# A change to a kernel

A Trainium2 kernel in raw Bass for eight cores. Each change is traced through the code before it is run; then its result is given, and at the end why.

## The inputs

From the reference program:

~~~python
kernel_name = 'mk_seq_preln_d1_jaxref_1024_600205'
def setup_inputs(seed: int = 0):
    np.random.seed(seed)
    _w = jnp.asarray
    def _L0_attn_setup():
        import jax, jax.numpy as jnp
        import numpy as np
        MAX_DISTANCE = 10
        BIAS_SCALE = 0.01
        def distance_bias(seq_len, dtype):
            pos = jnp.arange(seq_len, dtype=dtype)
            d = jnp.abs(pos[None, :] - pos[:, None])
            return jnp.clip(d, 0, MAX_DISTANCE) * BIAS_SCALE
        key = jax.random.key(seed)
        k1, k2 = jax.random.split(key)
        B, S, D_IN, D_OUT = (4, 2048, 1024, 1024)
        x = jax.random.normal(k1, (B, S, D_IN), dtype=jnp.float32)
        W = jax.random.normal(k2, (D_OUT, D_IN), dtype=jnp.float32) * (1.0 / np.sqrt(D_IN))
        b = jnp.zeros((D_OUT,), dtype=jnp.float32)
        return {'x': x, 'W': W, 'b': b}
    _L0_attn_in = _L0_attn_setup()
    def _L0_ffn_setup():
        import jax, jax.numpy as jnp
        import numpy as np
        EPS = 1e-05
        @jax.custom_vjp
        def ste_quantize(w):
            scale = jnp.maximum(jnp.mean(jnp.abs(w)), EPS)
            return jnp.clip(jnp.round(w / scale), -1.0, 1.0)
        def _ste_fwd(w):
            return (ste_quantize(w), None)
        def _ste_bwd(_, g):
            return (g,)
        ste_quantize.defvjp(_ste_fwd, _ste_bwd)
        key = jax.random.key(seed)
        k1, k2 = jax.random.split(key)
        x = jax.random.normal(k1, (8, 8192, 1024), dtype=jnp.float32)
        weight = jax.random.normal(k2, (1024, 1024), dtype=jnp.float32) * 0.02
        return {'x': x, 'weight': weight}
    _L0_ffn_in = _L0_ffn_setup()
    _d = {
        "L0_attn_x": _L0_attn_in["x"],
        "L0_attn_W": _L0_attn_in["W"],
        "L0_attn_b": _L0_attn_in["b"],
        "L0_ffn_weight": _L0_ffn_in["weight"],
    }
    _x0 = _d["L0_attn_x"]
    _d["L0_attn_x"] = jax.random.normal(jax.random.fold_in(jax.random.key(seed), 1), (8, 4096, 1024), dtype=_x0.dtype)
    del _x0
    return _d
~~~

## The kernel

This version passes the check below. Parts that the changes do not touch are left out, as marked.

~~~python
import contextlib
import numpy as np
import concourse.bass as bass
import concourse.mybir as mybir
from concourse.bass_utils import run_bass_kernel_spmd
F32 = mybir.dt.float32
BF16 = mybir.dt.bfloat16
AF = mybir.ActivationFunctionType
ALU = mybir.AluOpType
AXX = mybir.AxisListType.X
P = 128
D = 1024
NH = D // P
S = 4096
NST = S // P
NCH = S // 512
EPS = 1e-5
MAXD = 10
BSCALE = 0.01
BWID = P + MAXD - 1
EPITCH = S + P
KiB = 1024
ARENA = 16512
ARENA_END = 229344
class Queue:
    def __init__(self, name, sem, chained):
        self.name = name
        self.sem = sem
        self.chained = chained
        self.n = 0
        self.ops = []
    def op(self, fn, *waits):
        self.n += 1
        self.ops.append((fn, waits, (self.sem, self.n), 1, None))
        return (self.sem, self.n)
    def dma(self, slot, fn, *waits):
        slot.v += 16
        self.ops.append((fn, waits, (slot.sem, slot.v), 16, None))
        return (slot.sem, slot.v)
    def last(self):
        return (self.sem, self.n)
    def emit(self, eng):
        seen = {}
        done = 0
        def wait(tok):
            sem, v = tok
            if v <= 0 or seen.get(sem.name, 0) >= v:
                return
            seen[sem.name] = v
            eng.wait_ge(sem, v)
        for fn, waits, post, amt, _ in self.ops:
            for tok in waits:
                if tok is not None:
                    wait(tok)
            if self.chained and amt == 1 and done:
                wait((self.sem, done))
            inst = fn(eng, wait)
            inst.then_inc(post[0], amt)
            if amt == 1:
                done = post[1]
class Slot:
    def __init__(self, sem):
        self.sem = sem
        self.v = 0
def build_nc():
    nc = bass.Bass("TRN2", target_bir_lowering=False,
                   detect_race_conditions=False)
    x_d = nc.dram_tensor("x", [S, D], F32, kind="ExternalInput").ap()
    wt_d = nc.dram_tensor("wt", [NH, P, D], F32, kind="ExternalInput").ap()
    b_d = nc.dram_tensor("b", [D], F32, kind="ExternalInput").ap()
    ft_d = nc.dram_tensor("ft", [D, D], F32, kind="ExternalInput").ap()
    out_d = nc.dram_tensor("out", [S, D], F32, kind="ExternalOutput").ap()
    wq_d = nc.dram_tensor("wqscr", [D, D], BF16, kind="Internal").ap()
    es_d = nc.dram_tensor("escr", [S, EPITCH], F32, kind="Internal").ap()
    with contextlib.ExitStack() as ctx:
        bank = [ctx.enter_context(nc.psum_tensor(f"pb{i}", [P, 512], F32))
                for i in range(6)]
        tbank = [ctx.enter_context(nc.psum_tensor(f"pt{i}", [P, 1024], BF16))
                 for i in range(2)]
        nviews = [0]
        def at(off, cols, dt, tag):
            nviews[0] += 1
            h = nc.alloc_sbuf_tensor_at(f"{tag}_{nviews[0]}", [P, cols], dt,
                                        offset=ARENA + off)
            size = cols * (4 if dt == F32 else 2)
            assert ARENA + off + size <= ARENA_END, (tag, off, size)
            return h[:, :]
        R_FT = 0
        R_F = 64 * KiB
        R_WT = 128 * KiB
        R_CM = 144 * KiB
        R_LN = 160 * KiB
        R_ER = 176 * KiB
        R_XB = 184 * KiB
        R_PT0 = 196 * KiB
        R_MISC = 204 * KiB
# ... lines 97 to 100 left out
        WT = at(R_WT, NH * D, BF16, "WT")
        cmax = at(R_CM, S, F32, "cmax")
        lnb = [at(R_LN + i * 2 * KiB, D, BF16, f"lnb{i}") for i in range(2)]
        ln1T = [at(R_PT0, NH * 512, BF16, "ln1Ta"),
                at(R_LN + 4 * KiB, NH * 512, BF16, "ln1Tb")]
        NER = 4
# ... lines 107 to 132 left out
        def misc(cols, dt, tag):
            o = (mo[0] + 31) // 32 * 32
            mo[0] = o + cols * (4 if dt == F32 else 2)
            return at(o, cols, dt, tag)
        idb = misc(P, BF16, "idb")
        idf = misc(P, F32, "idf")
        band = misc(BWID, F32, "band")
        tmp = misc(P, F32, "tmp")
        rm = misc(NST * 9, F32, "rm")
        negm = misc(NST, F32, "negm")
        lrow = misc(NST, F32, "lrow")
        b_sb = misc(NH, F32, "bsb")
        st = misc(64, F32, "st")
        def col(c, n=1):
            return st[:, c:c + n]
        BST, MV, STD, RSTD = 0, 24, 28, 30
        EPSC, ZERO, ONE2 = 32, 33, 34
        SCALE, HTH, NHTH, TOT = 36, 37, 38, 39
        RL, ABS8, ROWB, L31 = 40, 44, 52, 56
        def mksem(name):
            return ctx.enter_context(nc.semaphore(name))
        PE = Queue("tensor", mksem("pe"), False)
        DVE = Queue("vector", mksem("dve"), True)
        ACT = Queue("scalar", mksem("act"), True)
        POOL = Queue("gpsimd", mksem("pool"), True)
        SP = Queue("sync", mksem("sp"), False)
        sl_x = [Slot(mksem(f"dx{i}")) for i in range(8)]
        sl_w = [Slot(mksem(f"dw{i}")) for i in range(NH)]
        sl_b = Slot(mksem("db"))
        sl_e = [Slot(mksem(f"de{i}")) for i in range(NER)]
        sl_ekeep = [Slot(mksem(f"df{i}")) for i in range(16)]
        sl_row = [Slot(mksem(f"dr{i}")) for i in range(3)]
        sl_col = [Slot(mksem(f"dc{i}")) for i in range(3)]
        sl_res = [Slot(mksem(f"ds{i}")) for i in range(2)]
        sl_xt = [Slot(mksem(f"dk{i}")) for i in range(2)]
        sl_ft = [Slot(mksem(f"dh{i}")) for i in range(NCH)]
        sl_p31 = [Slot(mksem(f"dz{i}")) for i in range(4)]
        sl_pt = [Slot(mksem(f"dt{i}")) for i in range(2)]
        sl_lt = Slot(mksem("dl"))
        sl_o = Slot(mksem("do"))
        sl_o2 = [Slot(mksem(f"dp{i}")) for i in range(2)]
        POOL.op(lambda e, w: e.iota(
            tmp[:, :], [[1, P]], channel_multiplier=0,
            allow_small_or_imprecise_dtypes=True))
# ... lines 177 to 190 left out
        t_const = DVE.op(lambda e, w: e.memset(col(ONE2, 2), 1.0))
# ... lines 192 to 194 left out
        def emit_band():
            DVE.op(lambda e, w: e.tensor_scalar(
                band[:, :], band[:, :], col(ROWB), -float(MAXD - 1),
                ALU.subtract, ALU.add))
            DVE.op(lambda e, w: e.tensor_scalar(
                fband2[:, :], band[:, :], -1.0, float(MAXD),
                ALU.mult, ALU.add))
            DVE.op(lambda e, w: e.tensor_scalar_add(
                band[:, :], band[:, :], float(MAXD)))
            DVE.op(lambda e, w: e.tensor_tensor(
                band[:, :], band[:, :], fband2[:, :], ALU.min))
            return DVE.op(lambda e, w: e.tensor_scalar(
                band[:, :], band[:, :], 0.0, -BSCALE, ALU.max, ALU.mult))
        fband2 = at(R_ER, BWID, F32, "band2")
        def warm(n):
            def t_warm(e, w):
                inst = None
                for _ in range(n):
                    inst = e.matmul(bank[0][:, 0:P], idf[:, :], idf[:, :],
                                    start=True, stop=True)
                return inst
            PE.op(t_warm, t_idf)
        warm(20)
        tfree = [None, None]
        tcount = [0]
        def tpack(srcs, waits, evac_q, dst, dst3, evac_waits):
            i = tcount[0] % 2
            tcount[0] += 1
            tb = tbank[i]
            def pe(e, w):
                inst = None
                for k, s_ in enumerate(srcs):
                    inst = e.transpose(tb[:, k * P:(k + 1) * P], s_, idb[:, :])
                return inst
            tp = PE.op(pe, tfree[i], t_idb, *waits)
            src = tb[:, 0:len(srcs) * P]
            if dst3:
# ... lines 232 to 235 left out
            else:
                ev = ACT.op(lambda e, w: e.copy(dst, src), tp, *evac_waits)
            tfree[i] = ev
            return tp, ev
        def tdma(slot, dst, src, *waits):
            return SP.dma(slot, lambda e, w: e.dma_start_transpose(
                dst, src), *waits)
        x_tok = {}
        apply_tok = {}
        xtr_tok = {}
        ln1T_tok = {}
        rstd_tok = {}
        fproj_pe = {}
        def xbuf(s):
            return xe[s - 4] if 4 <= s < 8 else xb[s % 4]
        def x_load(s):
            w = apply_tok.get(s - 8 if s < 12 else s - 4)
            k = s if s < 8 else s % 4
            x_tok[s] = SP.dma(sl_x[k], lambda e, w_: e.dma_start(
                xbuf(s)[:, :], x_d[s * P:(s + 1) * P, :]), w)
        def ln_moments(src, k, *waits):
            b0 = BST + 12 * k
            DVE.op(lambda e, w: e.bn_stats(col(b0, 6), src[:, 0:512]), *waits)
            DVE.op(lambda e, w: e.bn_stats(col(b0 + 6, 6), src[:, 512:1024]))
            return DVE.op(lambda e, w: e.bn_aggr(col(MV + 2 * k, 2),
                                                 col(b0, 12)))
        def ln_rstd(k, t):
            ACT.op(lambda e, w: e.activation(
                col(STD + k), col(MV + 2 * k + 1), AF.Ln, bias=col(EPSC),
                scale=1.0), t, t_const)
            return ACT.op(lambda e, w: e.activation(
                col(RSTD + k), col(STD + k), AF.Exp, bias=col(ZERO),
                scale=-0.5))
        mom_tok = {}
        def ln_stats(s):
            mom_tok[s] = ln_moments(xbuf(s), s % 2, x_tok[s])
        def ln_rs(s):
            rstd_tok[s] = ln_rstd(s % 2, mom_tok[s])
        def ln_apply(s):
            k = s % 2
            apply_tok[s] = DVE.op(lambda e, w: e.tensor_scalar(
                lnb[k][:, :], xbuf(s)[:, :], col(MV + 2 * k),
                col(RSTD + k), ALU.subtract, ALU.mult),
                rstd_tok[s], xtr_tok.get(s - 2))
            if s < 4:
                x_load(s + 8)
            elif 8 <= s < NST - 4:
                x_load(s + 4)
        def xtrans(s, q=None):
            k, pos = s % 2, s % 4
            dst = ln1T[s // 4 % 2].rearrange("p (c x) -> p c x", c=NH)[
                :, :, pos * P:(pos + 1) * P]
            if s >= 8:
                xtr_tok[s] = ln1T_tok[s] = tdma(
                    sl_xt[k], dst, lnb[k][:, :], apply_tok[s],
                    fproj_pe[s // 4 - 2])
                return
            srcs = [lnb[k][:, j * P:(j + 1) * P] for j in range(NH)]
            xtr_tok[s], ln1T_tok[s] = tpack(
                srcs, [apply_tok[s]], q or ACT, dst, True,
                [fproj_pe.get(s // 4 - 2)])
        cast_tok = {}
        fT_tok = {}
        fbank_free = [None, None]
        def w_load(h):
            sl_w[h].tok = SP.dma(sl_w[h], lambda e, w: e.dma_start(
                wst[h][:, :], wt_d[h]))
        def w_cast(h):
            if h in (0, 2):
                cast_tok[h] = ACT.op(lambda e, w: e.copy(
                    WT[:, h * D:(h + 1) * D], wst[h][:, :]), sl_w[h].tok)
                return
            cast_tok[h] = POOL.op(lambda e, w: e.tensor_copy(
                WT[:, h * D:(h + 1) * D], wst[h][:, :]), sl_w[h].tok)
        fcount = [0]
        def fproj(c, h, u=None):
            b = fcount[0] % 2
            fcount[0] += 1
            bk = bank[4 + b]
            r0, n = (0, 512) if u is None else (256 * u, 256)
            def pe(e, w):
                inst = None
                for dc in range(NH):
                    inst = e.matmul(
                        bk[:, 0:n], WT[:, h * D + dc * P:h * D + (dc + 1) * P],
                        ln1T[c % 2][:, dc * 512 + r0:dc * 512 + r0 + n],
                        start=(dc == 0), stop=(dc == NH - 1))
                return inst
            tp = PE.op(pe, fbank_free[b], cast_tok[h],
                       *[ln1T_tok[4 * c + i]
                         for i in range(r0 // P, (r0 + n) // P)])
            fproj_pe[c] = tp
            base = h * S + c * 512 + r0
            fbank_free[b] = ACT.op(lambda e, w: e.activation(
                fT[:, base:base + n], bk[:, 0:n], AF.Identity,
                bias=b_sb[:, h:h + 1], scale=1.0), tp, t_b)
            for v in ((0, 1) if u is None else (u,)):
                fT_tok[(c, h, v)] = fbank_free[b]
        f_tok = {}
        def ftrans(c, h):
            dst = f_sb[:, 4 * c * D:4 * (c + 1) * D].rearrange(
                "p (s x) -> p s x", s=4)[:, :, h * P:(h + 1) * P]
            src = fT[:, h * S + c * 512:h * S + (c + 1) * 512]
            free = []
            for s in range(4 * c, 4 * c + 4):
                if s == 12:
                    free.append(ab_tok[NH - 1])
                if s >= 16:
                    free.append(q_tok[(s - 16) // 2])
                if s in wqb_strip:
                    free.append(wqst_tok[wqb_strip.index(s)])
            if c == NCH - 1:
                free += [pT_tok[(NST - 1, g)] for g in range(4)]
            t = tdma(sl_ft[c], dst, src, fT_tok[(c, NH - 1, 0)],
                     fT_tok[(c, NH - 1, 1)], *free)
            for s in range(4 * c, 4 * c + 4):
                f_tok[s] = t
        ecount = [0]
        ebank_free = [None] * 4
        er_count = [0]
        er_free = [(None, None)] * NER
        store_toks = {}
        nq_of = {}
        e_last_dve = {}
        e_last_pe = [None]
        fT_free = []
        def egroup(I, q, late=None):
            hi = I - 4 * q
            lo = max(0, hi - 3)
            n = (hi - lo + 1) * P
            c0 = lo * P
            i = ecount[0] % 4
            ecount[0] += 1
            bk = bank[i]
            def pe(e, w):
                inst = None
                for h in range(NH):
                    w(fT_tok[(I // 4, h, I % 4 // 2)])
                    inst = e.matmul(
                        bk[:, 0:n], fT[:, h * S + I * P:h * S + (I + 1) * P],
                        fT[:, h * S + c0:h * S + c0 + n],
                        start=(h == 0), stop=(h == NH - 1))
                return inst
            tp = PE.op(pe, ebank_free[i])
            e_last_pe[0] = tp
            if I >= NST - 2:
                dst = eB[NST - 1 - I][:, c0:c0 + n]
                slot = sl_ekeep[8 * (NST - 1 - I) + q]
                free = (fproj_pe[NCH - 1], None)
                r = None
            else:
                r = er_count[0] % NER
                er_count[0] += 1
                dst = ering[r][:, 0:n]
                slot = sl_e[r]
                free = er_free[r]
            if late is not None:
                late.append(lambda: egroup_out(
                    I, q, i, r, n, c0, dst, slot, free, tp))
            else:
                egroup_out(I, q, i, r, n, c0, dst, slot, free, tp)
        def egroup_out(I, q, i, r, n, c0, dst, slot, free, tp):
            bk = bank[i]
            ta = ACT.op(lambda e, w: e.copy(dst, bk[:, 0:n]), tp, *free)
            ebank_free[i] = ta
            ready = ta
            if q == 0:
                bw = min(n, BWID)
                ready = DVE.op(lambda e, w: e.tensor_tensor(
                    dst[:, n - bw:n], dst[:, n - bw:n],
                    band[:, BWID - bw:BWID], ALU.add), ta)
            tm = DVE.op(lambda e, w: e.reduce_max(
                rm[:, I * 9 + q:I * 9 + q + 1], dst, AXX), ta)
            m = n - P if q == 0 else n
            if m:
                tm = DVE.op(lambda e, w: e.tensor_tensor(
                    cmax[:, c0:c0 + m], cmax[:, c0:c0 + m], dst[:, 0:m],
                    ALU.max), t_cm0)
            ts = (ACT if q else SP).dma(slot, lambda e, w: e.dma_start(
                es_d[I * P:(I + 1) * P, c0:c0 + n], dst), ready)
            store_toks.setdefault(I, []).append(ts)
            if I < NST - 2:
                er_free[r] = (ts, tm)
            nq_of[I] = q + 1
            e_last_dve[I] = tm
        def nq(I):
            return (I + 4) // 4
        MB, MC = bank[4], bank[5]
        negm_tok = {}
        mb_tok = {}
        mb_free = [None]
        mc_free = [None]
        def mfin_col(I, *waits):
            q = nq_of[I]
            k = q + (1 if I < NST - 1 else 0)
            if I < NST - 1:
                t = PE.op(lambda e, w: e.transpose(
                    MC[:, 0:P], cmax[:, I * P:(I + 1) * P], idf[:, :]),
                    mc_free[0], *waits)
                mc_free[0] = DVE.op(lambda e, w: e.reduce_max(
                    rm[:, I * 9 + q:I * 9 + q + 1], MC[:, 0:P], AXX), t)
            negm_tok[I] = DVE.op(lambda e, w: e.reduce_max(
                negm[:, I:I + 1], rm[:, I * 9:I * 9 + k], AXX, negate=True))
        tmp_free = [None]
        tmp_tok = {}
        def mfin_tmp(I):
            tmp_tok[I] = DVE.op(lambda e, w: e.tensor_scalar(
                tmp[:, :], idf[:, :], 0.0, negm[:, I:I + 1], ALU.mult,
                ALU.add), tmp_free[0])
        def mfin_row(I):
            t = tmp_tok[I]
            mb_tok[I] = tmp_free[0] = PE.op(lambda e, w: e.transpose(
                MB[:, 0:P], tmp[:, :], idf[:, :]), t, mb_free[0])
        row_tok = {}
        col_tok = {}
        exp_tok = {}
        expc_tok = {}
# ... lines 453 to 456 left out
        def eslot(I):
            return (NST - 1 - I) % 3
        def loadE(I):
            k = eslot(I)
            if I == NST - 3:
                free = [*fT_free]
            elif I == NST - 4:
                free = [exp_tok[NST - 1], sub_tok[NST - 2]] + store_toks[
                    NST - 1]
            elif I == NST - 5:
                free = [exp_tok[I + 3], expc_tok[I + 3]] + store_toks[NST - 2]
            else:
                free = [exp_tok[I + 3], expc_tok[I + 3]]
            n = (I + 1) * P
            stored = store_toks[I] if I >= NST - 4 else []
            q = SP if I >= NST - 4 else ACT
            row_tok[I] = q.dma(sl_row[k], lambda e, w: e.dma_start(
                eB[k][:, 0:n], es_d[I * P:(I + 1) * P, 0:n]),
                *free, *stored)
            below = []
            if I >= NST - 5:
                for J in range(I + 1, NST):
                    below += store_toks[J]
            col_tok[I] = q.dma(sl_col[k], lambda e, w: e.dma_start(
                eB[k][:, n:S].rearrange("p (j x) -> p j x", x=P),
                es_d[(I + 1) * P:S, I * P:(I + 1) * P].rearrange(
                    "(j p) x -> p j x", p=P)), *free, *below)
        def sub(I):
            n = NST - 1 - I
            dst = eB[eslot(I)][:, (I + 1) * P:S]
            src = dst
            if I == NST - 2:
                src = eB[0][:, I * P:(I + 1) * P]
            dst = dst.rearrange("p (j x) -> p j x", x=P)
            src = src.rearrange("p (j x) -> p j x", x=P)
            mbv = MB[:, 0:P].unsqueeze(1).broadcast_to([P, n, P])
            sub_tok[I] = mb_free[0] = DVE.op(lambda e, w: e.tensor_tensor(
                dst, src, mbv, ALU.add), col_tok.get(I), mb_tok[I])
        def prow(I):
            return p31 if I == NST - 1 else p_sb
        def exp_row(I):
            n = (I + 1) * P
            src = eB[eslot(I)][:, 0:n]
            exp_tok[I] = ACT.op(lambda e, w: e.activation(
                p_sb[:, 0:n], src, AF.Exp, bias=negm[:, I:I + 1],
                scale=1.0, accum_out=lrow[:, I:I + 1]),
                negm_tok[I], row_tok.get(I), ptr_tok.get(I + 1),
                *fT_free)
        def exp_row31(g):
            c = slice(g * D, (g + 1) * D)
            exp_tok[NST - 1] = exp_tok[(NST - 1, g)] = ACT.op(
                lambda e, w: e.activation(
                    p31[:, c], eB[0][:, c], AF.Exp,
                    bias=negm[:, NST - 1:NST], scale=1.0,
                    accum_out=col(L31 + g)), negm_tok[NST - 1])
        def exp_col(I):
            if I == NST - 1:
                return
            n = (I + 1) * P
            k = eslot(I)
            expc_tok[I] = ACT.op(lambda e, w: e.activation(
                pT[I % 2][:, n:S], eB[k][:, n:S], AF.Exp, bias=col(ZERO),
                scale=1.0), sub_tok[I], av_pe.get(I + 2), *fT_free)
        def npack(I):
            return (I + 8) // 8
        def ptrans31(g):
            c = slice(g * D, (g + 1) * D)
            pT_tok[(31, g)] = tdma(
                sl_p31[g], pT[1][:, c].rearrange("p (c x) -> p c x", x=P),
                p31[:, c], exp_tok[(31, g)])
        def ptrans(I):
            n = (I + 1) * P
            ptr_tok[I] = tdma(
                sl_pt[I % 2], pT[I % 2][:, 0:n].rearrange(
                    "p (c x) -> p c x", x=P),
                p_sb[:, 0:n], exp_tok[I], av_pe.get(I + 2))
            for g in range(npack(I)):
                pT_tok[(I, g)] = ptr_tok[I]
# ... lines 535 to 565 left out
        def lmm(I):
            if I == NST - 1:
                return
            l_pe[I] = acc_free[0] = PE.op(lambda e, w: e.matmul(
                MC[:, 256:258], acc[:, 0:P], col(ONE2, 2), start=True,
                stop=True), csum_tok[I], mc_free[0])
        def rl(I):
            k = RL + I % 2
            if I == NST - 1:
                DVE.op(lambda e, w: e.reduce_sum(
                    col(k), col(L31, 4), AXX), exp_tok[I])
                rl_tok[I] = DVE.op(lambda e, w: e.reciprocal(col(k), col(k)))
                return
            mc_free[0] = DVE.op(lambda e, w: e.tensor_tensor(
                col(k), MC[:, 256:257], lrow[:, I:I + 1], ALU.add),
                l_pe[I], exp_tok[I])
            rl_tok[I] = DVE.op(lambda e, w: e.reciprocal(col(k), col(k)))
        out1_tok = {}
        res_tok = {}
        def res_load(I):
            free = [out1_tok.get((I + 2, 1)), *fT_free]
            res_tok[I] = SP.dma(sl_res[I % 2], lambda e, w: e.dma_start(
                xres[I % 2][:, :], x_d[I * P:(I + 1) * P, :]), *free)
        def av(I, nb, j0, j1):
            order = list(range(I + 1, NST)) + list(range(0, I + 1))
            def pe(e, w):
                inst = None
                for pos in range(j0, j1):
                    j = order[pos]
                    if j > I:
                        w(expc_tok[I])
                    else:
                        w(pT_tok[(I, j // 8)])
                    w(f_tok[j])
                    inst = e.matmul(
                        bank[nb][:, :], pT[I % 2][:, j * P:(j + 1) * P],
                        f_sb[:, j * D + nb * 512:j * D + (nb + 1) * 512],
                        start=(pos == 0), stop=(pos == NST - 1))
                return inst
            waits = []
            if j0 == 0:
                waits = [out1_tok.get((I + 1, nb)), ebank_free[nb]]
            av_pe[I] = PE.op(pe, *waits)
        def out1_half(I, nb):
            s0 = nb * 512
            out1_tok[(I, nb)] = DVE.op(lambda e, w: e.scalar_tensor_tensor(
                out1[I % 2][:, s0:s0 + 512], bank[nb][:, :],
                col(RL + I % 2), xres[I % 2][:, s0:s0 + 512],
                ALU.mult, ALU.add), av_pe[I], res_tok[I], rl_tok[I],
                *[t for r in er_free for t in r])
        ln2_rstd = {}
# ... lines 617 to 620 left out
        fin_tok = {}
        o_tok = {}
        ln2_mom = {}
        def ln2_moments(I):
            ln2_mom[I] = ln_moments(out1[I % 2], I % 2)
        def ln2_apply(I):
            k = I % 2
            ln2_rstd[I] = ln_rstd(k, ln2_mom[I])
            ln2_tok[I] = DVE.op(lambda e, w: e.tensor_scalar(
                ln2[:, :], out1[k][:, :], col(MV + 2 * k), col(RSTD + k),
                ALU.subtract, ALU.mult), ln2_rstd[I], ln2T_rd.get(I + 1))
        def ln2_trans(I):
            ln2T_rd[I] = ln2T_tok[I] = tdma(
                sl_lt, ln2T.rearrange("p (c x) -> p c x", x=P), ln2[:, :],
                ln2_tok[I], ffn_pe.get(I + 1))
        wq_tok = [None]
        def ffn(I):
            for nb in range(2):
                bk = bank[2 + nb]
                def pe(e, w, nb=nb, bk=bk):
                    inst = None
                    for c in range(NH):
                        inst = e.matmul(
                            bk[:, :], ln2T[:, c * P:(c + 1) * P],
                            wqT[:, c * D + nb * 512:c * D + (nb + 1) * 512],
                            start=(c == 0), stop=(c == NH - 1))
                    return inst
                ffn_pe[I] = PE.op(pe, ln2T_tok[I], wq_tok[0],
                                  ebank_free[2 + nb], fin_tok.get((I + 1, nb)))
                ffn_pe[(I, nb)] = ffn_pe[I]
        def final(I):
            for nb in range(2):
                s0 = nb * 512
                fin_tok[(I, nb)] = DVE.op(
                    lambda e, w, s0=s0, nb=nb: e.scalar_tensor_tensor(
                        outb[:, s0:s0 + 512], bank[2 + nb][:, :], col(SCALE),
                        out1[I % 2][:, s0:s0 + 512], ALU.mult, ALU.add),
                    ffn_pe[(I, nb)], o_tok.get(I + 1))
            o_tok[I] = SP.dma(sl_o, lambda e, w: e.dma_start(
                out_d[I * P:(I + 1) * P, :], outb[:, :]), fin_tok[(I, 1)])
        def ln2_stats0(nb):
            src = out1[0][:, nb * 512:(nb + 1) * 512]
            DVE.op(lambda e, w: e.bn_stats(col(BST + 6 * nb, 6), src))
        def tail():
# ... lines 665 to 680 left out
            for nb in range(2):
                def pe(e, w, nb=nb):
                    inst = None
                    for c in range(NH):
                        w(ev[c // 4])
                        inst = e.matmul(
                            bank[4 + nb][:, :], ln2T0[:, c * P:(c + 1) * P],
                            wqT[:, c * D + nb * 512:c * D + (nb + 1) * 512],
                            start=(c == 0), stop=(c == NH - 1))
                    return inst
                tp = PE.op(pe, mb_free[0], mc_free[0])
                cs = slice(nb * 512, nb * 512 + 512)
                t = DVE.op(lambda e, w, cs=cs, nb=nb: e.scalar_tensor_tensor(
                    xres[1][:, cs], bank[4 + nb][:, :], col(SCALE),
                    out1[0][:, cs], ALU.mult, ALU.add), tp)
                SP.dma(sl_o2[nb], lambda e, w, cs=cs: e.dma_start(
                    out_d[0:P, cs], xres[1][:, cs]), t)
        ft_tok = {}
# ... lines 699 to 701 left out
        def ft_load(c):
            ft_tok[c] = SP.dma(sl_w[c], lambda e, w: e.dma_start(
                wst[c][:, :], ft_d[c * P:(c + 1) * P, :]), cast_tok[c])
        def absum(c):
            ab_tok[c] = ACT.op(lambda e, w: e.activation(
                absj[:, :], wst[c][:, :], AF.Abs, bias=col(ZERO), scale=1.0,
                accum_out=col(ABS8 + c)), ft_tok[c], apply_tok[7])
        def scale_prep():
            DVE.op(lambda e, w: e.reduce_sum(col(TOT), col(ABS8, 8), AXX),
                   ab_tok[7])
            t = DVE.op(lambda e, w: e.tensor_scalar(
                tmp[:, :], idf[:, :], 0.0, col(TOT), ALU.mult, ALU.add))
            i = ecount[0] % 4
            ecount[0] += 1
            bk = bank[i]
            tp = PE.op(lambda e, w: e.matmul(
                bk[:, 0:2], tmp[:, :], col(ONE2, 2), start=True,
                stop=True), t, ebank_free[i])
            tmp_free[0] = tp
            ebank_free[i] = DVE.op(lambda e, w: e.tensor_scalar(
                col(SCALE), bk[:, 0:1], 1.0 / (D * D), EPS, ALU.mult,
                ALU.max), tp)
            DVE.op(lambda e, w: e.tensor_scalar_mul(
                col(HTH), col(SCALE), 0.5))
            return DVE.op(lambda e, w: e.tensor_scalar_mul(
                col(NHTH), col(SCALE), -0.5))
        def quant(c):
            dst = wqb[c]
            DVE.op(lambda e, w: e.tensor_scalar(
                dst[:, :], wst[c][:, :], col(NHTH), None, ALU.is_lt),
                ft_tok[c])
            q_tok[c] = DVE.op(lambda e, w: e.scalar_tensor_tensor(
                dst[:, :], wst[c][:, :], col(HTH), dst[:, :], ALU.is_gt,
                ALU.subtract))
            wqst_tok[c] = SP.dma(sl_w[c], lambda e, w: e.dma_start(
                wq_d[c * P:(c + 1) * P, :], dst[:, :]), q_tok[c])
        def wq_load():
            wq_tok[0] = SP.dma(sl_w[0], lambda e, w: e.dma_start(
                wqT.rearrange("p (c x) -> p c x", c=NH),
                wq_d.rearrange("(c p) x -> p c x", p=P)),
                *fT_free, *[wqst_tok[c] for c in range(NH)])
        for s in range(4):
            x_load(s)
        for h in range(NH):
# ... lines 746 to 748 left out
        for h in (1, 3, 4, 5, 6, 7):
            w_cast(h)
        def ln_done(k, q=None):
            ln_apply(k)
            xtrans(k, q)
# ... lines 754 to 761 left out
        w_cast(0)
        ln_done(1)
        warm(4)
        ln_stats(3)
        ln_rs(3)
        fproj(0, 0, 0)
        ln_done(2, DVE)
        w_cast(2)
        fproj(0, 1, 0)
        fproj(0, 2, 0)
        ln_done(3, DVE)
        for u, h in ((0, 3), (1, 0), (1, 1), (0, 4), (1, 2), (0, 5), (1, 3),
                     (0, 6), (1, 4), (1, 5), (0, 7), (1, 6), (1, 7)):
            fproj(0, h, u)
        emit_band()
        late = []
        ln_stats(4)
        ln_rs(4)
        ln_stats(5)
        ln_rs(5)
        egroup(0, 0, late)
        egroup(1, 0, late)
        ln_done(4)
        ln_stats(6)
        ln_rs(6)
        egroup(2, 0, late)
        ln_done(5)
        ln_stats(7)
        ln_rs(7)
        egroup(3, 0, late)
        for fn in late[:2]:
            fn()
        fproj(1, 0, 0)
        ln_done(6)
        for fn in late[2:]:
            fn()
        fproj(1, 1, 0)
        fproj(1, 2, 0)
        ln_done(7)
        for h in range(3, NH):
            fproj(1, h, 0)
            if h < 7:
                fproj(1, h - 3, 1)
            ftrans(0, h - 3)
        for h in range(4, NH):
            fproj(1, h, 1)
            if h > 4:
                ftrans(0, h)
        def tile_tasks(s):
            return [lambda: ln_stats(s), lambda: ln_rs(s),
                    lambda: ln_apply(s), lambda: xtrans(s)]
        def stage(c):
            todo = {}
            def at_slot(i, fn):
                todo.setdefault(i, []).append(fn)
            es = [(I, q) for I in range(4 * c, 4 * c + 4)
                  for q in range(nq(I))]
            if c == NCH - 1:
                es = [(I, q) for I in (31, 30, 29, 28) for q in range(nq(I))]
            items = [lambda I=I, q=q: egroup(I, q) for I, q in es]
            if c + 1 < NCH:
                step = len(items) / NH
                for h in range(NH - 1, -1, -1):
                    items.insert(int(h * step + step / 2),
                                 lambda h=h: fproj(c + 1, h))
            n = len(items)
            if c + 2 < NCH:
                for k in range(4):
                    for i, fn in enumerate(tile_tasks(4 * c + 8 + k)):
                        at_slot(k * n // 4 + i, fn)
            if c == 1:
                for k in range(NH):
                    at_slot(2 * k, lambda k=k: ft_load(k))
            if c == 2:
                for k in range(NH):
                    at_slot(1 + 2 * k, lambda k=k: absum(k))
                at_slot(n - 1, scale_prep)
            for c_, i, k in ((3, 1, 0), (3, 4, 1), (3, 13, 2), (3, 19, 3),
                             (4, 4, 4), (4, 18, 5), (5, 4, 6), (5, 20, 7)):
                if c == c_:
                    at_slot(i, lambda k=k: quant(k))
            if c < NCH - 1:
                for h in range(NH):
                    at_slot(n * (h + 2) // 11 + 1, lambda h=h: ftrans(c, h))
            else:
                at_slot(9, lambda: mfin_col(31))
                for g in range(4):
                    at_slot(9 + 3 * g, lambda g=g: exp_row31(g))
                    at_slot(9 + 3 * g, lambda g=g: ptrans31(g))
                at_slot(18, lambda: (mfin_col(30, e_last_dve[30]),
                                     mfin_tmp(30)))
                at_slot(20, lambda: mfin_row(30))
                at_slot(20, lambda: sub(30))
                for h in range(NH):
                    at_slot(22 + h, lambda h=h: ftrans(c, h))
            for i, item in enumerate(items):
                item()
                for fn in todo.pop(i, []):
                    fn()
            assert not todo, todo
        for k in range(4):
            for fn in tile_tasks(8 + k):
                fn()
        for c in range(1, NCH):
            stage(c)
        fT_free += [e_last_pe[0]] + [f_tok[4 * c] for c in range(NCH)]
        res_load(31)
        loadE(29)
        rl(31)
        exp_col(30)
        exp_row(30)
        ptrans(30)
        wq_load()
        loadE(28)
        last_cm = e_last_dve[28]
        for I in range(NST - 1, -1, -1):
            nx, nn, pv = I - 1, I - 2, I + 1
            first = I == NST - 1
            if not first:
                if nx >= 0:
                    exp_col(nx)
                ln2_moments(pv)
            if nn >= 0 and not first:
                mfin_col(nn, last_cm)
                mfin_tmp(nn)
# ... lines 887 to 890 left out
            marks = {}
            def at_mark(nb, pos, fn):
                marks.setdefault((nb, pos), []).append(fn)
            if not first:
# ... lines 895 to 924 left out
            def _(eng):
                PE.emit(eng)
            @block.vector
            def _(eng):
                DVE.emit(eng)
            @block.scalar
            def _(eng):
                ACT.emit(eng)
            @block.sync
            def _(eng):
                SP.emit(eng)
                eng.wait_ge(sl_o.sem, sl_o.v)
                for sl in sl_o2:
                    eng.wait_ge(sl.sem, sl.v)
            @block.gpsimd
            def _(eng):
                POOL.emit(eng)
    return nc
_NC_CACHE = {}
def get_nc():
    if S not in _NC_CACHE:
        _NC_CACHE[S] = build_nc()
    return _NC_CACHE[S]
def kernel(L0_attn_x, L0_attn_W, L0_attn_b, L0_ffn_weight):
    x = np.ascontiguousarray(np.asarray(L0_attn_x))
    W = np.asarray(L0_attn_W)
# ... lines 951 to 962 left out
~~~

## The check

Each version is built for the chip and then run in the instruction-level simulator with its race detector on. The run must end, and the outputs must be finite and agree with the reference within bounds. A version can fail by a data race, a semaphore race, a deadlock, NaN or inf, wrong values, a read of memory that it has not written, or a refusal by the build. The simulator fills memory that was never written with NaN and refuses most reads of bytes that still belong to an earlier tile.

## Change 1, to the kernel above

~~~diff
--- before.py
+++ after.py
@@ -145,7 +145,7 @@
         st = misc(64, F32, "st")
         def col(c, n=1):
             return st[:, c:c + n]
-        BST, MV, STD, RSTD = 0, 24, 28, 30
+        BST, MV, STD, RSTD = 0, 12, 20, 24
         EPSC, ZERO, ONE2 = 32, 33, 34
         SCALE, HTH, NHTH, TOT = 36, 37, 38, 39
         RL, ABS8, ROWB, L31 = 40, 44, 52, 56
@@ -158,6 +158,8 @@
         SP = Queue("sync", mksem("sp"), False)
         sl_x = [Slot(mksem(f"dx{i}")) for i in range(8)]
         sl_w = [Slot(mksem(f"dw{i}")) for i in range(NH)]
+        sl_xp = [Slot(mksem(f"dg{i}")) for i in range(4)]
+        sl_wq = Slot(mksem("dq"))
         sl_b = Slot(mksem("db"))
         sl_e = [Slot(mksem(f"de{i}")) for i in range(NER)]
         sl_ekeep = [Slot(mksem(f"df{i}")) for i in range(16)]
@@ -250,31 +252,34 @@
             return xe[s - 4] if 4 <= s < 8 else xb[s % 4]
         def x_load(s):
             w = apply_tok.get(s - 8 if s < 12 else s - 4)
-            k = s if s < 8 else s % 4
-            x_tok[s] = SP.dma(sl_x[k], lambda e, w_: e.dma_start(
+            q, slot = (SP, sl_x[s]) if s < 8 else (POOL, sl_xp[s % 4])
+            x_tok[s] = q.dma(
+                slot, lambda e, w_: e.dma_start(
                 xbuf(s)[:, :], x_d[s * P:(s + 1) * P, :]), w)
         def ln_moments(src, k, *waits):
-            b0 = BST + 12 * k
-            DVE.op(lambda e, w: e.bn_stats(col(b0, 6), src[:, 0:512]), *waits)
-            DVE.op(lambda e, w: e.bn_stats(col(b0 + 6, 6), src[:, 512:1024]))
+            DVE.op(lambda e, w: e.bn_stats(col(BST, 6), src[:, 0:512]),
+                   *waits)
+            DVE.op(lambda e, w: e.bn_stats(col(BST + 6, 6), src[:, 512:1024]))
             return DVE.op(lambda e, w: e.bn_aggr(col(MV + 2 * k, 2),
-                                                 col(b0, 12)))
-        def ln_rstd(k, t):
+                                                 col(BST, 12)))
+        def ln_rstd(k, t, n=1):
             ACT.op(lambda e, w: e.activation(
-                col(STD + k), col(MV + 2 * k + 1), AF.Ln, bias=col(EPSC),
-                scale=1.0), t, t_const)
+                col(STD + k, n), st[:, MV + 2 * k + 1:MV + 2 * (k + n):2],
+                AF.Ln, bias=col(EPSC), scale=1.0), t, t_const)
             return ACT.op(lambda e, w: e.activation(
-                col(RSTD + k), col(STD + k), AF.Exp, bias=col(ZERO),
+                col(RSTD + k, n), col(STD + k, n), AF.Exp, bias=col(ZERO),
                 scale=-0.5))
         mom_tok = {}
         def ln_stats(s):
-            mom_tok[s] = ln_moments(xbuf(s), s % 2, x_tok[s])
-        def ln_rs(s):
-            rstd_tok[s] = ln_rstd(s % 2, mom_tok[s])
+            mom_tok[s] = ln_moments(xbuf(s), s % 4, x_tok[s])
+        def ln_rs(s, n=1):
+            t = ln_rstd(s % 4, mom_tok[s + n - 1], n)
+            for i in range(n):
+                rstd_tok[s + i] = t
         def ln_apply(s):
-            k = s % 2
+            k = s % 4
             apply_tok[s] = DVE.op(lambda e, w: e.tensor_scalar(
-                lnb[k][:, :], xbuf(s)[:, :], col(MV + 2 * k),
+                lnb[s % 2][:, :], xbuf(s)[:, :], col(MV + 2 * k),
                 col(RSTD + k), ALU.subtract, ALU.mult),
                 rstd_tok[s], xtr_tok.get(s - 2))
             if s < 4:
@@ -285,7 +290,7 @@
             k, pos = s % 2, s % 4
             dst = ln1T[s // 4 % 2].rearrange("p (c x) -> p c x", c=NH)[
                 :, :, pos * P:(pos + 1) * P]
-            if s >= 8:
+            if s >= 16:
                 xtr_tok[s] = ln1T_tok[s] = tdma(
                     sl_xt[k], dst, lnb[k][:, :], apply_tok[s],
                     fproj_pe[s // 4 - 2])
@@ -351,7 +356,7 @@
             for s in range(4 * c, 4 * c + 4):
                 f_tok[s] = t
         ecount = [0]
-        ebank_free = [None] * 4
+        ebank_free = [[]] * 4
         er_count = [0]
         er_free = [(None, None)] * NER
         store_toks = {}
@@ -376,7 +381,7 @@
                         fT[:, h * S + c0:h * S + c0 + n],
                         start=(h == 0), stop=(h == NH - 1))
                 return inst
-            tp = PE.op(pe, ebank_free[i])
+            tp = PE.op(pe, *ebank_free[i])
             e_last_pe[0] = tp
             if I >= NST - 2:
                 dst = eB[NST - 1 - I][:, c0:c0 + n]
@@ -396,9 +401,9 @@
                 egroup_out(I, q, i, r, n, c0, dst, slot, free, tp)
         def egroup_out(I, q, i, r, n, c0, dst, slot, free, tp):
             bk = bank[i]
-            ta = ACT.op(lambda e, w: e.copy(dst, bk[:, 0:n]), tp, *free)
-            ebank_free[i] = ta
-            ready = ta
+            ta = ready = ACT.op(lambda e, w: e.copy(dst, bk[:, 0:n]), tp,
+                                *free)
+            ebank_free[i] = [ta]
             if q == 0:
                 bw = min(n, BWID)
                 ready = DVE.op(lambda e, w: e.tensor_tensor(
@@ -411,7 +416,7 @@
                 tm = DVE.op(lambda e, w: e.tensor_tensor(
                     cmax[:, c0:c0 + m], cmax[:, c0:c0 + m], dst[:, 0:m],
                     ALU.max), t_cm0)
-            ts = (ACT if q else SP).dma(slot, lambda e, w: e.dma_start(
+            ts = POOL.dma(slot, lambda e, w: e.dma_start(
                 es_d[I * P:(I + 1) * P, c0:c0 + n], dst), ready)
             store_toks.setdefault(I, []).append(ts)
             if I < NST - 2:
@@ -420,6 +425,8 @@
             e_last_dve[I] = tm
         def nq(I):
             return (I + 4) // 4
+        tmp_free = [None]
+        tmp_tok = {}
         MB, MC = bank[4], bank[5]
         negm_tok = {}
         mb_tok = {}
@@ -436,8 +443,6 @@
                     rm[:, I * 9 + q:I * 9 + q + 1], MC[:, 0:P], AXX), t)
             negm_tok[I] = DVE.op(lambda e, w: e.reduce_max(
                 negm[:, I:I + 1], rm[:, I * 9:I * 9 + k], AXX, negate=True))
-        tmp_free = [None]
-        tmp_tok = {}
         def mfin_tmp(I):
             tmp_tok[I] = DVE.op(lambda e, w: e.tensor_scalar(
                 tmp[:, :], idf[:, :], 0.0, negm[:, I:I + 1], ALU.mult,
@@ -469,15 +474,14 @@
                 free = [exp_tok[I + 3], expc_tok[I + 3]]
             n = (I + 1) * P
             stored = store_toks[I] if I >= NST - 4 else []
-            q = SP if I >= NST - 4 else ACT
-            row_tok[I] = q.dma(sl_row[k], lambda e, w: e.dma_start(
+            row_tok[I] = ACT.dma(sl_row[k], lambda e, w: e.dma_start(
                 eB[k][:, 0:n], es_d[I * P:(I + 1) * P, 0:n]),
                 *free, *stored)
             below = []
             if I >= NST - 5:
                 for J in range(I + 1, NST):
                     below += store_toks[J]
-            col_tok[I] = q.dma(sl_col[k], lambda e, w: e.dma_start(
+            col_tok[I] = ACT.dma(sl_col[k], lambda e, w: e.dma_start(
                 eB[k][:, n:S].rearrange("p (j x) -> p j x", x=P),
                 es_d[(I + 1) * P:S, I * P:(I + 1) * P].rearrange(
                     "(j p) x -> p j x", p=P)), *free, *below)
@@ -584,7 +588,7 @@
         res_tok = {}
         def res_load(I):
             free = [out1_tok.get((I + 2, 1)), *fT_free]
-            res_tok[I] = SP.dma(sl_res[I % 2], lambda e, w: e.dma_start(
+            res_tok[I] = POOL.dma(sl_res[I % 2], lambda e, w: e.dma_start(
                 xres[I % 2][:, :], x_d[I * P:(I + 1) * P, :]), *free)
         def av(I, nb, j0, j1):
             order = list(range(I + 1, NST)) + list(range(0, I + 1))
@@ -604,7 +608,7 @@
                 return inst
             waits = []
             if j0 == 0:
-                waits = [out1_tok.get((I + 1, nb)), ebank_free[nb]]
+                waits = [out1_tok.get((I + 1, nb)), *ebank_free[nb]]
             av_pe[I] = PE.op(pe, *waits)
         def out1_half(I, nb):
             s0 = nb * 512
@@ -646,7 +650,7 @@
                             start=(c == 0), stop=(c == NH - 1))
                     return inst
                 ffn_pe[I] = PE.op(pe, ln2T_tok[I], wq_tok[0],
-                                  ebank_free[2 + nb], fin_tok.get((I + 1, nb)))
+                                  *ebank_free[2 + nb], fin_tok.get((I + 1, nb)))
                 ffn_pe[(I, nb)] = ffn_pe[I]
         def final(I):
             for nb in range(2):
@@ -706,21 +710,23 @@
             ab_tok[c] = ACT.op(lambda e, w: e.activation(
                 absj[:, :], wst[c][:, :], AF.Abs, bias=col(ZERO), scale=1.0,
                 accum_out=col(ABS8 + c)), ft_tok[c], apply_tok[7])
-        def scale_prep():
+        def scale_sum():
             DVE.op(lambda e, w: e.reduce_sum(col(TOT), col(ABS8, 8), AXX),
                    ab_tok[7])
-            t = DVE.op(lambda e, w: e.tensor_scalar(
+            tmp_tok[None] = DVE.op(lambda e, w: e.tensor_scalar(
                 tmp[:, :], idf[:, :], 0.0, col(TOT), ALU.mult, ALU.add))
+        def scale_prep():
             i = ecount[0] % 4
             ecount[0] += 1
             bk = bank[i]
             tp = PE.op(lambda e, w: e.matmul(
                 bk[:, 0:2], tmp[:, :], col(ONE2, 2), start=True,
-                stop=True), t, ebank_free[i])
+                stop=True), tmp_tok[None], *ebank_free[i])
             tmp_free[0] = tp
-            ebank_free[i] = DVE.op(lambda e, w: e.tensor_scalar(
+            t = DVE.op(lambda e, w: e.tensor_scalar(
                 col(SCALE), bk[:, 0:1], 1.0 / (D * D), EPS, ALU.mult,
                 ALU.max), tp)
+            ebank_free[i] = [t]
             DVE.op(lambda e, w: e.tensor_scalar_mul(
                 col(HTH), col(SCALE), 0.5))
             return DVE.op(lambda e, w: e.tensor_scalar_mul(
@@ -736,7 +742,7 @@
             wqst_tok[c] = SP.dma(sl_w[c], lambda e, w: e.dma_start(
                 wq_d[c * P:(c + 1) * P, :], dst[:, :]), q_tok[c])
         def wq_load():
-            wq_tok[0] = SP.dma(sl_w[0], lambda e, w: e.dma_start(
+            wq_tok[0] = POOL.dma(sl_wq, lambda e, w: e.dma_start(
                 wqT.rearrange("p (c x) -> p c x", c=NH),
                 wq_d.rearrange("(c p) x -> p c x", p=P)),
                 *fT_free, *[wqst_tok[c] for c in range(NH)])
@@ -771,45 +777,46 @@
         fproj(0, 2, 0)
         ln_done(3, DVE)
         for u, h in ((0, 3), (1, 0), (1, 1), (0, 4), (1, 2), (0, 5), (1, 3),
-                     (0, 6), (1, 4), (1, 5), (0, 7), (1, 6), (1, 7)):
+                     (0, 6), (1, 4)):
             fproj(0, h, u)
         emit_band()
         late = []
         ln_stats(4)
         ln_rs(4)
         ln_stats(5)
+        fproj(0, 5, 1)
+        fproj(0, 7, 0)
         ln_rs(5)
+        fproj(0, 6, 1)
+        ln_done(4)
+        fproj(0, 7, 1)
+        ln_stats(6)
         egroup(0, 0, late)
         egroup(1, 0, late)
-        ln_done(4)
-        ln_stats(6)
+        ln_done(5)
         ln_rs(6)
+        ln_stats(7)
         egroup(2, 0, late)
-        ln_done(5)
-        ln_stats(7)
         ln_rs(7)
+        ln_done(6)
         egroup(3, 0, late)
-        for fn in late[:2]:
-            fn()
         fproj(1, 0, 0)
-        ln_done(6)
-        for fn in late[2:]:
-            fn()
         fproj(1, 1, 0)
-        fproj(1, 2, 0)
         ln_done(7)
-        for h in range(3, NH):
-            fproj(1, h, 0)
-            if h < 7:
-                fproj(1, h - 3, 1)
-            ftrans(0, h - 3)
-        for h in range(4, NH):
-            fproj(1, h, 1)
-            if h > 4:
-                ftrans(0, h)
-        def tile_tasks(s):
-            return [lambda: ln_stats(s), lambda: ln_rs(s),
-                    lambda: ln_apply(s), lambda: xtrans(s)]
+        for i, (u, h) in enumerate((
+                (0, 2), (0, 3), (0, 4), (0, 5), (1, 0), (0, 6), (1, 1),
+                (0, 7), (1, 2), (1, 3), (1, 4), (1, 5), (1, 6), (1, 7))):
+            fproj(1, h, u)
+            if i < 4:
+                late[i]()
+            if 1 <= i < 9 and i % 2:
+                ln_stats(8 + i // 2)
+            if i == 9:
+                ln_rs(8, 4)
+            if i >= 10:
+                ln_done(8 + i - 10)
+            if 2 <= i < 10:
+                ftrans(0, i - 2)
         def stage(c):
             todo = {}
             def at_slot(i, fn):
@@ -822,27 +829,33 @@
             if c + 1 < NCH:
                 step = len(items) / NH
                 for h in range(NH - 1, -1, -1):
-                    items.insert(int(h * step + step / 2),
+                    items.insert(int(h * step + step / 2) if c > 1
+                                 else 3 + h * 5 // 8,
                                  lambda h=h: fproj(c + 1, h))
             n = len(items)
             if c + 2 < NCH:
+                s0 = 4 * c + 8
                 for k in range(4):
-                    for i, fn in enumerate(tile_tasks(4 * c + 8 + k)):
-                        at_slot(k * n // 4 + i, fn)
+                    at_slot(1 + k * n // 9, lambda k=k: ln_stats(s0 + k))
+                    at_slot(n // 2 + 2 + k * (n // 2 - 2) // 4,
+                            lambda k=k: ln_done(s0 + k))
+                at_slot(n // 2, lambda: ln_rs(s0, 4))
             if c == 1:
                 for k in range(NH):
                     at_slot(2 * k, lambda k=k: ft_load(k))
             if c == 2:
                 for k in range(NH):
                     at_slot(1 + 2 * k, lambda k=k: absum(k))
-                at_slot(n - 1, scale_prep)
-            for c_, i, k in ((3, 1, 0), (3, 4, 1), (3, 13, 2), (3, 19, 3),
+                at_slot(n - 1, scale_sum)
+            if c == 3:
+                at_slot(1, scale_prep)
+            for c_, i, k in ((3, 3, 0), (3, 6, 1), (3, 13, 2), (3, 19, 3),
                              (4, 4, 4), (4, 18, 5), (5, 4, 6), (5, 20, 7)):
                 if c == c_:
                     at_slot(i, lambda k=k: quant(k))
             if c < NCH - 1:
                 for h in range(NH):
-                    at_slot(n * (h + 2) // 11 + 1, lambda h=h: ftrans(c, h))
+                    at_slot(n * (h + 4) // 13 + 1, lambda h=h: ftrans(c, h))
             else:
                 at_slot(9, lambda: mfin_col(31))
                 for g in range(4):
@@ -850,8 +863,8 @@
                     at_slot(9 + 3 * g, lambda g=g: ptrans31(g))
                 at_slot(18, lambda: (mfin_col(30, e_last_dve[30]),
                                      mfin_tmp(30)))
-                at_slot(20, lambda: mfin_row(30))
-                at_slot(20, lambda: sub(30))
+                at_slot(22, lambda: mfin_row(30))
+                at_slot(22, lambda: sub(30))
                 for h in range(NH):
                     at_slot(22 + h, lambda h=h: ftrans(c, h))
             for i, item in enumerate(items):
@@ -859,19 +872,16 @@
                 for fn in todo.pop(i, []):
                     fn()
             assert not todo, todo
-        for k in range(4):
-            for fn in tile_tasks(8 + k):
-                fn()
         for c in range(1, NCH):
             stage(c)
         fT_free += [e_last_pe[0]] + [f_tok[4 * c] for c in range(NCH)]
         res_load(31)
-        loadE(29)
+        wq_load()
         rl(31)
         exp_col(30)
         exp_row(30)
         ptrans(30)
-        wq_load()
+        loadE(29)
         loadE(28)
         last_cm = e_last_dve[28]
         for I in range(NST - 1, -1, -1):
~~~

### Trace

1. The diff in order.
 - Statistic columns: BST 0-11, MV 12-19, STD 20-23, RSTD 24-27.
 - New semaphores dg0..3 (`sl_xp`) and dq (`sl_wq`).
 - `x_load` for s>=8 moves to POOL.
 - `ln_moments` uses one BST area. `ln_rstd` and `ln_rs` take n columns with a stride-2 source. k becomes s%4.
 - `xtrans` uses `tpack` up to s=15.
 - `ebank_free` holds lists.
 - E stores, `res_load` and `wq_load` move to POOL; all `loadE` DMAs move to ACT.
 - `scale_prep` is split, with `scale_sum` ahead of it.
 - The prologue, the `stage` slots and the order before the last loop change.

2. Columns. MV+2k+1 for k=3 is 19, STD+3=23, RSTD+3=27, and EPSC is 32, so nothing overlaps. For n=4, k=0 the source is `st[:, 13:20:2]`, columns 13, 15, 17, 19: four values against `col(20, 4)`. For n=1, k=3 it is 19:20:2, one value. These are fp32 SBUF reads with a free-dim step, legal for ScalarE. The shapes agree if slicing rounds up as Python does.

3. Can the shared BST be overwritten while in use? All its visible writers and readers are DVE ops, and `Queue("vector", ..., True)` waits on its own previous value before each op. `ln2_moments(1)` comes at the head of iteration I=0, while `ln2_stats0` needs out1[0], produced later. The tail's lines are partly left out; nothing printed puts another writer between them.

4. Can MV or RSTD be replaced too early?
 - Stats 8..11 are emitted at i=1, 3, 5, 7, after `ln_done(7)`, so apply(4..7) precede them on DVE.
 - `ln_rs(8, 4)` at i=9 waits `mom_tok[11]`, which on a chained queue covers 8..10 and the apply(7) read.
 - stats(12) writes MV[0] after apply(8), which waited for the ACT pair that read all four variances.
 - ln_rs(12,4) waits `mom_tok[15]`, behind apply(11). All directions are ordered.

5. x loads. x_load(8) waits `apply_tok[0]`, posts dg0=16 and fills xb[0]. x_load(12) waits `apply_tok[8]` and takes dg0 to 32. apply(8) follows stats(8), which waited for 16, so the second increment cannot help the first wait. The last, x_load(31), waits apply(27). Every stats call finds its token, since stage c's s0+k was loaded by apply(s0+k-4).

6. Transposes 8..15. xtrans(8) writes ln1T[0] with evacuation wait `fproj_pe.get(0)`, the last of the 16 fproj(0) calls. xtrans(12) writes ln1T[1] and waits the last fproj(1), emitted before stage 1. lnb reuse is covered: apply(10) waits `xtr_tok[8]`, the PE read. s=16 switches to the DMA with `fproj_pe[2]`, and apply(16) waits `xtr_tok[14]`. The dst3 evacuation lines in `tpack` are left out, but tiles 0..7 already enter that branch with the same kinds of arguments.

7. Prologue coverage.
 - fproj(0): u=0 takes h 0,1,2,3,4,5,6,7; u=1 takes 0,1,2,3,4, then 5,6,7. That is 16 calls.
 - (7,1) comes last, so the `ftrans` wait on (0,7,1) covers every earlier ACT evacuation.
 - egroup(2,0) waits only for u=1, and each (h,0) was evacuated before (h,1), so its rhs columns are complete.
 - fproj(1): (0,0), (1,0) and fourteen more give 16, ending at (7,1).

8. Late outputs. Groups 0..3 take banks 0..3 and ring slots 0..3; `late[i]()` runs at i=0..3, so `ebank_free` is set before stage 1 reads it. `[[]] * 4` shares one list, but every update assigns a new one. `fband2` lies over ering[0]: ACT passed `mom_tok[4]` in `ln_rs(4)`, behind `emit_band` on DVE, before late[0] copies there.

9. Stage slots.
 - Stage 1: 8 groups, and insert positions 7,6,6,5,4,4,3,3 give e0 e1 e2 f0 f1 e3 f2 f3 e4 f4 e5 f5 f6 e6 f7 e7, n=16.
 - Stats fall at 1,2,4,6, rs at 8, done at 10,11,13,14, ftrans up to 14. All are below 16.
 - Stage 2: n=20, `absum` ends at 15, `scale_sum` at 19.
 - Stage 3: n=24, `scale_prep` 1, quant(0) 3, quant(1) 6, first ftrans 8. Tokens used by ftrans(3) before still exist.
 - Stage 7: n=32, ftrans up to 29, row(30) at 22.

10. Scale split. tmp is written at the end of stage 2 and read by PE in stage 3; no visible DVE op writes tmp between, and `mfin_tmp(30)` waits `tmp_free`. The bank is chosen inside `scale_prep`, PE waits its list, and the next group on it waits the DVE read through `[t]`. `tmp_tok[None]` is set before it is read.

11. Stores on POOL. The ring copy waits the slot's previous (ts, tm), so sl_e increments never overlap. Does `loadE(26)`, with no `stored` list, still follow its stores? Rows 29 and 28 make 16 ring copies on ACT after all rows up to 27, so ACT itself waited for those older stores. Row 28's stores are waited for in loadE(28) and loadE(27), rows 29..31's in loadE(29). The loads issue from ACT, so the DRAM hazard closes on completion semaphores.

12. Removed SP order. `wq_load` used to stand behind loadE(29) and ptrans(30). It keeps `*fT_free` and all eight `wqst_tok`, and now has its own semaphore. The printed waits imply that wqT occupies former fT space, whose allocation is left out. loadE(28) into eB[0] keeps exp(31), sub(30) and the row-31 stores; loadE(27) keeps exp and expc of 30. `res_load` keeps out1(I+2) and `fT_free`.

13. Deadlock. Stored tokens refer to ops emitted earlier. Names resolved at emission, such as `fT_tok` in egroup, belong to ops placed before the one that waits for them. POOL, now carrying loads and stores, waits only for earlier work, so no cycle forms. Plain copies are legal on that queue, with no transpose among them; transposes remain one SP stream.

14. Weighing: no fault was found. The riskiest new access is the ACT load of escr behind POOL stores; `ta = ready = ACT.op(... tp, *free)`, with `free = er_free[r]`, closes it together with `stored` and `below`. Residual risk lies in the unseen overlays and tail lines. The forecast is that the version passes.

Verdict before the run: it passes the check (chance of passing: 83 in 100).

### Result

The version passed the check. It also gave the right result on a Trainium2 chip.

## Why change 1 passed

A near version failed with a data race:

~~~text
PsumBankConflict: PSUM bank conflict (core 0): Activation READ(pb1) and the earlier DVE READ(pb1) both use PSUM bank 1, partitions 0-31, and nothing orders them: the earlier instruction is DVE instruction #47 and engine Activation is only synchronized with DVE instructions through #44.
Prior Instruction I-5362 : DVE TensorTensor out=[dt.float32@er1_18_60_set+119:[[512, 128], [1, 137]]] in=[dt.float32@pb1_set+119:[[512, 128], [1, 137]], dt.float32@band_57_99_set:[[137, 128], [1, 137]]] op=AluOpType.add  update:S[dve]++1
Current Instruction I-7850 : ACT TensorCopy out=[dt.float32@er1_18_60_set:[[512, 128], [1, 119]]] in=[dt.float32@pb1_set:[[512, 128], [1, 119]]]  update:S[act]++1
~~~

From that version to this one:

~~~diff
--- before.py
+++ after.py
@@ -402,14 +402,12 @@
         def egroup_out(I, q, i, r, n, c0, dst, slot, free, tp):
             bk = bank[i]
-            bw = min(n, BWID) if q == 0 else 0
-            ta = tb = None
-            if n > bw:
-                ta = ACT.op(lambda e, w: e.copy(
-                    dst[:, 0:n - bw], bk[:, 0:n - bw]), tp, *free)
-            if bw:
-                tb = DVE.op(lambda e, w: e.tensor_tensor(
-                    dst[:, n - bw:n], bk[:, n - bw:n],
-                    band[:, BWID - bw:BWID], ALU.add), tp, *free)
-            ebank_free[i] = [ta, tb]
+            ta = ready = ACT.op(lambda e, w: e.copy(dst, bk[:, 0:n]), tp,
+                                *free)
+            ebank_free[i] = [ta]
+            if q == 0:
+                bw = min(n, BWID)
+                ready = DVE.op(lambda e, w: e.tensor_tensor(
+                    dst[:, n - bw:n], dst[:, n - bw:n],
+                    band[:, BWID - bw:BWID], ALU.add), ta)
             tm = DVE.op(lambda e, w: e.reduce_max(
                 rm[:, I * 9 + q:I * 9 + q + 1], dst, AXX), ta)
@@ -420,5 +418,5 @@
                     ALU.max), t_cm0)
             ts = POOL.dma(slot, lambda e, w: e.dma_start(
-                es_d[I * P:(I + 1) * P, c0:c0 + n], dst), ta, tb)
+                es_d[I * P:(I + 1) * P, c0:c0 + n], dst), ready)
             store_toks.setdefault(I, []).append(ts)
             if I < NST - 2:
~~~

The easiest place to break was the output of an E group, where ACT and DVE both work on one group's result. Here only `ta = ready = ACT.op(lambda e, w: e.copy(dst, bk[:, 0:n]), tp,` reads the PSUM bank. The band add reads and writes the SBUF tile `dst` and waits `ta`. PE reuses the bank only after `ebank_free[i] = [ta]`.

The near version split the bank: ACT copied `bk[:, 0:n - bw]` while DVE added the band straight from `bk[:, n - bw:n]`. Both waited only `tp` and `*free`. The message shows group 1, with n = 256 and bw = 137: ACT reads 119 columns of `pb1`, DVE the 137 from column 119. DVE's read is #47, and ACT is synchronized only through #44. Group 0 has n = bw = 128 and so no ACT copy.

The deciding rule is bank use per quadrant, not byte overlap. The message reports two reads of bank 1, partitions 0-31, that nothing orders. The PSUM page agrees: ScalarE and VectorE reads of one bank and quadrant at once collide, disjoint columns included, and return wrong data. The near version on a chip: not run. The passing version was right in the simulator and on the chip.

The trace in hindsight. The forecast was right. Step 11 did most of the work: ring copies wait for earlier stores, and `stored` and `below` cover rows 28 to 31. Step 10 closed the `scale_prep` bank through `[t]`. Step 8 followed banks 0 to 3 but never asked which engines read them inside `egroup_out`, the place where the near version broke. Step 14 named the DRAM loads as the riskiest access instead. Step 6 leaned on left-out `tpack` lines, step 3 on the tail, step 8 on the unprinted address of `ering`, and step 12 on the unprinted place of wqT. The pass settles these doubts for this version.

To carry over. When a change divides or merges the evacuation of one PSUM bank between ScalarE and VectorE, check that a wait orders their accesses per bank and quadrant, even when both only read and their columns are disjoint.
